# Adding the folded output bias to the residual rows: elementwise GpSimd work replaced by one accumulating DMA per step, with its semaphore counts

A Trainium2 kernel in raw Bass, reviewed for correctness before it was run.

## The reference

~~~python
import numpy as np
import jax
import jax.numpy as jnp
def _softmax(x, axis=-1):
    return jax.nn.softmax(x, axis=axis)
def _gelu(x):
    return jax.nn.gelu(x, approximate=True)
def _silu(x):
    return jax.nn.silu(x)
def _sigmoid(x):
    return jax.nn.sigmoid(x)
def _layernorm(x, axis=-1, eps=1e-05):
    m = jnp.mean(x, axis=axis, keepdims=True)
    v = jnp.var(x, axis=axis, keepdims=True)
    return (x - m) / jnp.sqrt(v + eps)
def _scatter_add(tgt, idx, src, axis=0):
    return tgt.at[idx].add(src)
def _segment_sum(src, seg, n):
    return jax.ops.segment_sum(src, seg, n)
kernel_name = 'mk_xattn_seq_d1_seqx_r2_498fbf'
def setup_inputs(seed: int=0):
    np.random.seed(seed)
    _w = jnp.asarray
    def _rec_inputs():
        import jax
        import jax.numpy as jnp
        _rk = jax.random.key(seed)
        x = -0.0003929 + 0.9999 * jax.random.normal(jax.random.fold_in(_rk, 1), (64, 256, 512), jnp.float32)
        _lenS = 256 - jax.random.randint(jax.random.fold_in(_rk, 7), (64,), 0, max(1, 256 // 4) + 1, jnp.int32)
        _lenS2 = 256 - jax.random.randint(jax.random.fold_in(_rk, 8), (64,), 0, max(1, 256 // 4) + 1, jnp.int32)
        _ctx_768P = jax.random.normal(jax.random.fold_in(_rk, 11), (64, 16, 384), jnp.float32)
        _ctx_768c = jax.random.dirichlet(jax.random.fold_in(_rk, 511), 0.3 * jnp.ones((16,), jnp.float32), (64, 256))
        _ctx_768t = jnp.einsum('bsk,bkd->bsd', _ctx_768c, _ctx_768P)
        _ctx_768t = _ctx_768t * jax.lax.rsqrt(jnp.mean(jnp.square(_ctx_768t)) + 1e-12) * 0.953939
        ctx_768 = -5.15168e-05 + 0.999825 * (_ctx_768t + 0.3 * jax.random.normal(jax.random.fold_in(_rk, 611), (64, 256, 384), jnp.float32))
        return (x, ctx_768)
    x, ctx_768 = _rec_inputs()
    def _L0_xattn_setup():
        import jax, jax.numpy as jnp
        import numpy as np
        D_TEXT, D_AUDIO, D_HID = (512, 384, 512)
        EPS = 1e-05
        def layer_norm(x, gamma, beta):
            mu = jnp.mean(x, axis=-1, keepdims=True)
            var = jnp.mean(jnp.square(x - mu), axis=-1, keepdims=True)
            return (x - mu) * jax.lax.rsqrt(var + EPS) * gamma + beta
        key = jax.random.key(seed)
        ks = jax.random.split(key, 8)
        B, L, S = (16, 512, 1024)
        def xavier(k, shape):
            bound = np.sqrt(6.0 / (shape[0] + shape[1]))
            return jax.random.uniform(k, shape, jnp.float32, -bound, bound)
        return {'H_l': jax.random.normal(ks[0], (B, L, D_TEXT), jnp.float32), 'H_a': jax.random.normal(ks[1], (B, S, D_AUDIO), jnp.float32), 'W_text': xavier(ks[2], (D_TEXT, D_HID)), 'b_text': jnp.zeros((D_HID,), jnp.float32), 'W_audio': xavier(ks[3], (D_AUDIO, D_HID)), 'b_audio': jnp.zeros((D_HID,), jnp.float32), 'W_out': xavier(ks[4], (D_HID, D_HID)), 'b_out': jnp.zeros((D_HID,), jnp.float32), 'g1': jnp.ones((D_HID,), jnp.float32), 'beta1': jnp.zeros((D_HID,), jnp.float32), 'g2': jnp.ones((D_HID,), jnp.float32), 'beta2': jnp.zeros((D_HID,), jnp.float32), 'g_out': jnp.ones((D_HID,), jnp.float32), 'beta_out': jnp.zeros((D_HID,), jnp.float32)}
    _L0_xattn_all = _L0_xattn_setup()
    _L0_xattn_in = {k: v for k, v in _L0_xattn_all.items() if k in ('W_text', 'b_text', 'W_audio', 'b_audio', 'W_out', 'b_out', 'g1', 'beta1', 'g2', 'beta2', 'g_out', 'beta_out')}
    del _L0_xattn_all
    return {'x': x, 'ctx_768': ctx_768, 'L0_xattn_W_text': _L0_xattn_in['W_text'], 'L0_xattn_b_text': _L0_xattn_in['b_text'], 'L0_xattn_W_audio': _L0_xattn_in['W_audio'], 'L0_xattn_b_audio': _L0_xattn_in['b_audio'], 'L0_xattn_W_out': _L0_xattn_in['W_out'], 'L0_xattn_b_out': _L0_xattn_in['b_out'], 'L0_xattn_g1': _L0_xattn_in['g1'], 'L0_xattn_beta1': _L0_xattn_in['beta1'], 'L0_xattn_g2': _L0_xattn_in['g2'], 'L0_xattn_beta2': _L0_xattn_in['beta2'], 'L0_xattn_g_out': _L0_xattn_in['g_out'], 'L0_xattn_beta_out': _L0_xattn_in['beta_out']}
def reference(x, ctx_768, L0_xattn_W_text, L0_xattn_b_text, L0_xattn_W_audio, L0_xattn_b_audio, L0_xattn_W_out, L0_xattn_b_out, L0_xattn_g1, L0_xattn_beta1, L0_xattn_g2, L0_xattn_beta2, L0_xattn_g_out, L0_xattn_beta_out):
    import jax
    import jax.numpy as jnp
    def _L0_xattn_ref(H_l, H_a, W_text, b_text, W_audio, b_audio, W_out, b_out, g1, beta1, g2, beta2, g_out, beta_out):
        import jax, jax.numpy as jnp
        import numpy as np
        D_TEXT, D_AUDIO, D_HID = (512, 384, 512)
        EPS = 1e-05
        def layer_norm(x, gamma, beta):
            mu = jnp.mean(x, axis=-1, keepdims=True)
            var = jnp.mean(jnp.square(x - mu), axis=-1, keepdims=True)
            return (x - mu) * jax.lax.rsqrt(var + EPS) * gamma + beta
        text_p = jnp.einsum('bld,dh->blh', H_l, W_text) + b_text
        audio_p = jnp.einsum('bsd,dh->bsh', H_a, W_audio) + b_audio
        Q = layer_norm(text_p, g1, beta1)
        K = layer_norm(audio_p, g2, beta2)
        V = audio_p
        scale = 1.0 / np.sqrt(D_HID).astype(np.float32)
        scores = jnp.einsum('blh,bsh->bls', Q, K) * scale
        alpha = jax.nn.softmax(scores, axis=-1)
        H_hyper = jnp.einsum('bls,bsh->blh', alpha, V)
        H_hyper = jnp.einsum('blh,hk->blk', H_hyper, W_out) + b_out
        return layer_norm(H_hyper + H_l, g_out, beta_out)
    x = _L0_xattn_ref(x, ctx_768, L0_xattn_W_text, L0_xattn_b_text, L0_xattn_W_audio, L0_xattn_b_audio, L0_xattn_W_out, L0_xattn_b_out, L0_xattn_g1, L0_xattn_beta1, L0_xattn_g2, L0_xattn_beta2, L0_xattn_g_out, L0_xattn_beta_out)
    return x
_drawn_inputs = setup_inputs
def setup_inputs(seed=0):
    import zlib
    import numpy as np
    out = dict(_drawn_inputs(seed))
    spreads = {'L0_xattn_b_text': (0.0, 0.506),
     'L0_xattn_b_audio': (0.0, 0.1),
     'L0_xattn_b_out': (0.0, 0.1),
     'L0_xattn_g1': (1.0, 0.2),
     'L0_xattn_beta1': (0.0, 0.502),
     'L0_xattn_g2': (1.0, 0.2),
     'L0_xattn_beta2': (0.0, 0.8),
     'L0_xattn_g_out': (1.0, 0.2),
     'L0_xattn_beta_out': (0.0, 0.1)}
    factors = {}
    for name, (base, spread) in spreads.items():
        noise = np.random.default_rng([zlib.crc32(name.encode()), seed]).standard_normal(out[name].shape)
        drawn = base * np.exp(spread * noise) if base else spread * noise
        out[name] = jnp.asarray(drawn.astype(out[name].dtype))
    for name, factor in factors.items():
        out[name] = (out[name] * factor).astype(out[name].dtype)
    return out
~~~

## The kernel before

This version passed the check below.

Parts that the change does not touch are left out, as marked.

~~~python
from contextlib import ExitStack
import numpy as np
import concourse.bass as bass
from concourse import mybir
F32 = mybir.dt.float32
F32R = mybir.dt.float32r
ALU = mybir.AluOpType
ACT = mybir.ActivationFunctionType
AX_X = mybir.AxisListType.X
P = 128
EPS = 1e-5
def cross_attention_kernel(nc, x_rows, xT, c_rows, cT, w_text, b_text, w_audio, b_audio, w_out, b_out,
                           g1, beta1, g2, beta2, g_out, beta_out, out):
    N, T, D = x_rows.shape[0], x_rows.shape[2], x_rows.shape[3]
    DC = c_rows.shape[3]
    H = w_text.shape[1]
    NB = 2
    LT = ST = T // NB
    L = S = LT * P
    DT, CT, HT = D // P, DC // P, H // P
    assert D == H == 4 * P and LT == ST == 2 and T == HT == DT and NB * L == 512 and N >= 6 and N % 2 == 0
    SCALE = float(1.0 / np.sqrt(np.float32(H)))
    with ExitStack() as stack:
        def sb(name, shape, dt=F32):
            return stack.enter_context(nc.sbuf_tensor(name, shape, dt))
        def bank(name):
            return stack.enter_context(nc.psum_tensor(name, [P, 512], F32))
        def sem(name):
            return stack.enter_context(nc.semaphore(name))
# ... lines 30 to 34 left out
        wao_hi, wao_lo = sb("wao_hi", [P, CT, H], F32R), sb("wao_lo", [P, CT, H], F32R)
        bao_row = sb("bao_row", [P, H])
        go_row, betao_row = sb("go_row", [P, H]), sb("betao_row", [P, H])
        ba_col, bt_col = sb("ba_col", [P, HT]), sb("bt_col", [P, HT])
# ... lines 39 to 45 left out
        c_hi, c_lo = sb("c_hi", [P, T, DC], F32R), sb("c_lo", [P, T, DC], F32R)
        y_rows = [sb(f"y_rows{n}", [P, T, H]) for n in range(2)]
        xT_hi, xT_lo = sb("xT_hi", [P, DT, T * P], F32R), sb("xT_lo", [P, DT, T * P], F32R)
        cT_hi, cT_lo = sb("cT_hi", [P, CT, T * P], F32R), sb("cT_lo", [P, CT, T * P], F32R)
# ... lines 50 to 65 left out
        score = [bank(f"score{b}") for b in range(NB)]
        wa_stage, wt_stage, wo_stage, waT_stage = k_cols, q_cols, y_rows[1], y_rows[0]
        wa_loaded, wo_loaded, wt_loaded = sem("wa_loaded"), sem("wo_loaded"), sem("wt_loaded")
        columns_loaded, rows_loaded = sem("columns_loaded"), sem("rows_loaded")
        x_loaded, c_loaded = sem("x_loaded"), sem("c_loaded")
        xT_loaded, cT_loaded = sem("xT_loaded"), sem("cT_loaded")
        stored = [sem(f"stored{t}") for t in range(T)]
# ... lines 73 to 102 left out
        y_scales = sem("y_scales")
        c_hi_made, c_split, x_biased = sem("c_hi_made"), sem("c_split"), sem("x_biased")
        y_scaled, y_ready = sem("y_scaled"), sem("y_ready")
        last_scaled = [sem("last_scaled_pool"), sem("last_scaled_dve")]
# ... lines 107 to 124 left out
        def _(sp):
# ... lines 126 to 131 left out
            def load_x(i, odd, t):
                sp.dma_start(y_rows[odd][:, t, :], x_rows[i, :, t, :]).then_inc(x_loaded, 16)
            sp.dma_start(wa_stage[:, 0:CT, :], w_audio.rearrange("(t p) h -> p t h", p=P)).then_inc(wa_loaded, 16)
            load_cT(0)
            columns = [(ba_col, b_audio), (bt_col, b_text), (g1_col, g1), (beta1_col, beta1),
                       (g2_col, g2), (beta2_col, beta2)]
            rows = [(bao_row, b_out), (go_row, g_out), (betao_row, beta_out)]
            for to, of in columns:
                sp.dma_start(to[:], of.rearrange("(t p) -> p t", p=P),
# ... lines 141 to 143 left out
            sp.dma_start(wo_stage[:], w_out.rearrange("(t p) h -> p t h", p=P)).then_inc(wo_loaded, 16)
            for to, of in rows:
                sp.dma_start(to[:], of.partition_broadcast(P)).then_inc(rows_loaded, 16)
            def store_y(j, odd, t):
                wait_apart(sp, y_ready, T * j + t + 1)
                sp.dma_start(out[j, :, t, :], y_rows[odd][:, t, :]).then_inc(stored[t], 16)
            def step(i, odd, first=False, last=False):
                if not isinstance(i, int) or i >= 2:
# ... lines 152 to 178 left out
            for t, by, count in ((0, 1, 1), (2, 1, 2), (1, 0, 1), (3, 1, 3)):
                sp.wait_ge(last_ready[by], count)
                sp.dma_start(out[N - 1, :, t, :], y_rows[1][:, t, :]).then_inc(stored[t], 16)
            for t in range(T):
                sp.wait_ge(stored[t], 16 * N)
        @block.tensor
        def _(pe):
# ... lines 186 to 213 left out
            def spread_rs(i, to, rs, rstd, spread):
                pe.wait_ge(rstd, i + 1)
                transposes(to, [rs[:, t:t + 1].broadcast_to([P, P]) for t in range(T)]).then_inc(spread, 1)
            def turn_p(j, b):
                pe.wait_ge(probs_made, T * j + LT * (b + 1))
                transposes(turn[b], [probs[:, LT * b + l, s * P:(s + 1) * P] for s in range(ST) for l in range(LT)]
                           ).then_inc(pT_done, 1)
            def scores(i, b, l):
                at = LT * b + l
                rows, keys = slice(at * P, (at + 1) * P), slice(b * S, (b + 1) * S)
                done = product(score[b][:, l * S:(l + 1) * S],
                               [(qT_hi[:, h, rows], qT_lo[:, h, rows], kT_hi[:, h, keys], kT_lo[:, h, keys])
                                for h in range(HT)], qT_split if at == 0 else None, HT * i)
                if l == LT - 1:
# ... lines 228 to 241 left out
            def output_part(j, t, d):
                pe.wait_ge(pc_split, CT * j + d + 1)
                rows = slice(t * P, (t + 1) * P)
                hi, lo = pcT_hi[:, d, rows], pcT_lo[:, d, rows]
                nc.tensor.matmul(wide[t][:], hi, wao_hi[:, d, :], start=(d == 0), stop=False)
                nc.tensor.matmul(wide[t][:], hi, wao_lo[:, d, :], start=False, stop=False)
# ... lines 248 to 262 left out
            def fold_bias():
                pe.wait_ge(q_centred, HT)
                for h in range(HT):
                    done = nc.tensor.matmul(wide[CT][:], ba_col[:, h:h + 1].broadcast_to([P, P]), wo_stage[:, h, :],
                                            start=(h == 0), stop=(h == HT - 1))
                done.then_inc(bao_done, 1)
# ... lines 269 to 323 left out
                scores(i, 0, 0)
                scores(i, 0, 1)
                scores(i, 1, 0)
                scores(i, 1, 1)
                if first:
                    pe.wait_ge(wao_split, CT)
                    pe.wait_ge(bao_made, 1)
            run_steps(pe, step)
            turn_p(N - 1, 0)
            pe.wait_ge(q_centred, HT * N)
            output(N - 2, T - 1)
            turn_p(N - 1, 1)
            for b in range(NB):
                for d in range(CT):
                    if b == 0 and d == 2:
                        pe.wait_ge(pT_split, NB * (N - 1) + 1)
                    probs_context(N - 1, d, range(b, b + 1))
            for t in range(T):
                output(N - 1, t)
        @block.scalar
        def _(act):
            def xT_high(i, d):
                act.wait_ge(xT_loaded, 16 * (i + 1))
                wait(act, q_done, T * i)
                nc.scalar.copy(xT_hi[:, d, :], xT_in[:, d, :]).then_inc(xT_hi_made, 1)
            def cT_high(i, d):
                act.wait_ge(cT_loaded, 16 * (i + 1))
                wait(act, k_done, T * i)
                nc.scalar.copy(cT_hi[:, d, :], cT_in[:, d, :]).then_inc(cT_hi_made, 1)
            def pT_high(j, b):
                act.wait_ge(pT_done, NB * j + b + 1)
                wait(act, pc_done, CT * j)
                nc.scalar.copy(pT_hi[:, b, :], turn[b][:]).then_inc(pT_hi_made, 1)
            def pc_high(j, d):
                act.wait_ge(pc_done, CT * j + d + 1)
                wait(act, out_done, T * j)
                of = (score[0], score[1], turn[0])[d]
                nc.scalar.copy(pcT_hi[:, d, :], of[:]).then_inc(pc_hi_made, 1)
            def centre(to, h, bias, done, i, centred, squared):
                act.wait_ge(done, HT * i + h + 1)
                nc.scalar.activation(squares[:, h, :], wide[h][:], ACT.Square, bias=bias[:, h:h + 1]).then_inc(squared, 1)
                nc.scalar.activation(to[:, h, :], wide[h][:], ACT.Identity, bias=bias[:, h:h + 1]).then_inc(centred, 1)
            def k_centre(i, h):
                wait(act, kT_split, HT * (i - 1) + h + 1)
                wait(act, q_summed, i)
                centre(k_cols, h, bac_col, k_done, i, k_centred, k_squared)
            def q_centre(i, h):
                wait(act, qT_split, HT * (i - 1) + h + 1)
                act.wait_ge(k_summed, i + 1)
                centre(q_cols, h, btc_col, q_done, i, q_centred, q_squared)
            def k_high(i, h):
                act.wait_ge(k_normed, HT * i + h + 1)
                nc.scalar.activation(kT_hi[:, h, :], k_cols[:, h, :], ACT.Identity,
                                     bias=beta2_col[:, h:h + 1]).then_inc(kT_hi_made, 1)
            def q_high(i, h):
                act.wait_ge(q_normed, HT * i + h + 1)
                nc.scalar.activation(qT_hi[:, h, :], q_cols[:, h, :], ACT.Identity,
                                     bias=beta1_col[:, h:h + 1]).then_inc(qT_hi_made, 1)
            def y_norm(j, odd, t):
                act.wait_ge(y_scales, T * j + t + 1)
                nc.scalar.activation(y_rows[odd][:, t, :], y_rows[odd][:, t, :], ACT.Identity,
                                     scale=y_sc[:, t, 0:1], bias=y_sc[:, t, 1:2]).then_inc(y_normed, 1)
            def exponentials(i, b):
                act.wait_ge(neg_max_made, NB * i + b + 1)
                wait(act, pT_done, NB * (i - 1) + b + 1)
                wait(act, sums_inverted, i)
                for l in range(LT):
                    at = LT * b + l
                    nc.scalar.activation(probs[:, at, :], score[b][:, l * S:(l + 1) * S], ACT.Exp,
                                         scale=SCALE, bias=neg_max[:, at:at + 1],
                                         accum_out=row_sum[:, at:at + 1]).then_inc(probs_made, 1)
            def wao_high(d):
                act.wait_ge(wao_done, d + 1)
                nc.scalar.copy(wao_hi[:, d, :], wide[d][:]).then_inc(wao_hi_made, 1)
            def wa_high():
                act.wait_ge(wa_mean_made, 1)
                for d in range(CT):
                    nc.scalar.activation(wa_hi[:, d, :], wa_stage[:, d, :], ACT.Identity,
                                         bias=wa_mean[:, d:d + 1]).then_inc(wa_hi_made, 1)
            def waT_copy(h):
                act.wait_ge(waT_done, h + 1)
                nc.scalar.copy(waT_stage[:, h, 0:DC], wide[h][:, 0:DC]).then_inc(waT_copied, 1)
            waT_copy(0)
            waT_copy(1)
            wa_high()
            for d in range(CT):
                cT_high(0, d)
            waT_copy(2)
            waT_copy(3)
            act.wait_ge(wa_split, CT)
            act.wait_ge(b_centred, 2)
            def step(i, odd, first=False, last=False):
                j = i - 1
                if not first:
                    pT_high(j, 0)
                k_centre(i, 0)
                if not isinstance(i, int) or i >= 2:
                    y_norm(i - 2, odd, 2)
                if not first:
                    pT_high(j, 1)
                xT_high(i, 0)
                k_centre(i, 1)
                k_centre(i, 2)
                xT_high(i, 1)
                xT_high(i, 2)
                if not isinstance(i, int) or i >= 2:
                    y_norm(i - 2, odd, 3)
                xT_high(i, 3)
                k_centre(i, 3)
                if first:
                    act.wait_ge(wt_split, DT)
                q_centre(i, 0)
                q_centre(i, 1)
                k_high(i, 0)
                k_high(i, 1)
                q_centre(i, 2)
                k_high(i, 2)
                k_high(i, 3)
                q_centre(i, 3)
                if first:
                    wao_high(0)
                    wao_high(1)
                else:
                    for d in range(CT):
                        pc_high(j, d)
                for h in range(HT):
                    q_high(i, h)
                if first:
                    wao_high(2)
                if not last:
                    cT_high(i + 1, 0)
                    cT_high(i + 1, 1)
                    cT_high(i + 1, 2)
                if not first:
                    y_norm(j, 1 - odd, 0)
                exponentials(i, 0)
                if not first:
                    y_norm(j, 1 - odd, 1)
                exponentials(i, 1)
            run_steps(act, step)
            for b in range(NB):
                pT_high(N - 1, b)
            y_norm(N - 2, 0, 2)
            for d in range(CT):
                pc_high(N - 1, d)
            y_norm(N - 2, 0, 3)
            for t in range(T):
                y_norm(N - 1, 1, t)
        @block.vector
        def _(dve):
            def low(to, whole, hi):
                return nc.vector.tensor_tensor(to, whole, hi.bitcast(F32), ALU.subtract)
            def xT_low(i, d):
                dve.wait_ge(xT_hi_made, DT * i + d + 1)
                low(xT_lo[:, d, :], xT_in[:, d, :], xT_hi[:, d, :]).then_inc(xT_split, 1)
            def cT_low(i, d):
                dve.wait_ge(cT_hi_made, CT * i + d + 1)
                low(cT_lo[:, d, :], cT_in[:, d, :], cT_hi[:, d, :]).then_inc(cT_split, 1)
            def pT_low(j, b):
                dve.wait_ge(pT_hi_made, NB * j + b + 1)
                low(pT_lo[:, b, :], turn[b][:], pT_hi[:, b, :]).then_inc(pT_split, 1)
            def pc_low(j, d):
                dve.wait_ge(pc_hi_made, CT * j + d + 1)
                of = (score[0], score[1], turn[0])[d]
                low(pcT_lo[:, d, :], of[:], pcT_hi[:, d, :]).then_inc(pc_split, 1)
            def add_square(i, paired, squared, added):
                dve.wait_ge(paired, i + 1)
                dve.wait_ge(squared, HT * i + 3)
                nc.vector.tensor_tensor(squares[:, 2, :], squares[:, 0, :], squares[:, 2, :],
                                        ALU.add).then_inc(added, 1)
            def sum_squares(i, squared, added, summed, sum_turned, before):
                wait(dve, sum_turned, before)
                dve.wait_ge(added, i + 1)
                dve.wait_ge(squared, HT * (i + 1))
                nc.vector.tensor_tensor(square_sum[:], squares[:, 2, :], squares[:, 3, :],
                                        ALU.add).then_inc(summed, 1)
            def sum_rows(i, of, turned, ssq, made):
                dve.wait_ge(turned, i + 1)
                nc.vector.reduce_sum(ssq[:], of[:].rearrange("p (t f) -> p t f", t=T), AX_X).then_inc(made, 1)
            def norm(i, h, rs, cols, gain, centred, spread, normed):
                if h == 0:
                    dve.wait_ge(spread, i + 1)
                dve.wait_ge(centred, HT * i + h + 1)
                nc.vector.scalar_tensor_tensor(out=cols[:, h, :], in0=cols[:, h, :], scalar=gain[:, h:h + 1],
                                               in1=rs[:], op0=ALU.mult, op1=ALU.mult).then_inc(normed, 1)
            def shifted_low(i, h, lo, hi, cols, shift, hi_made, split):
                dve.wait_ge(hi_made, HT * i + h + 1)
                nc.vector.scalar_tensor_tensor(out=lo[:, h, :], in0=cols[:, h, :], scalar=shift[:, h:h + 1],
                                               in1=hi[:, h, :].bitcast(F32), op0=ALU.add,
                                               op1=ALU.subtract).then_inc(split, 1)
            def k_norm(i, h):
                norm(i, h, turn[0], k_cols, g2_col, k_centred, k_rs_spread, k_normed)
            def q_norm(i, h):
                norm(i, h, turn[1], q_cols, g1_col, q_centred, q_rs_spread, q_normed)
            def k_low(i, h):
                shifted_low(i, h, kT_lo, kT_hi, k_cols, beta2_col, kT_hi_made, kT_split)
            def q_low(i, h):
                shifted_low(i, h, qT_lo, qT_hi, q_cols, beta1_col, qT_hi_made, qT_split)
            def y_sum(j, odd, t):
                dve.wait_ge(out_done, T * j + t + 1)
                dve.wait_ge(x_biased, T * j + t + 1)
                dve.wait_ge(sums_inverted, j + 1)
                rows = y_rows[odd][:, t, :]
                nc.vector.scalar_tensor_tensor(out=rows, in0=wide[t][:], scalar=row_inv[:, t:t + 1],
                                               in1=rows, op0=ALU.mult, op1=ALU.add).then_inc(y_summed, 1)
            def y_stat(j, odd, t):
                dve.wait_ge(y_summed, T * j + t + 1)
                nc.vector.bn_stats(y_bn[:, t, :], y_rows[odd][:, t, :]).then_inc(y_stats, 1)
            def y_moment(j, t):
                wait_apart(dve, y_stats, T * j + t + 1)
                nc.vector.bn_aggr(y_mv[:, t, :], y_bn[:, t, :]).then_inc(y_moments, 1)
            def maxima(i, b):
                tiles = slice(LT * b, LT * (b + 1))
                dve.wait_ge(score_done, NB * i + b + 1)
                nc.vector.reduce_max(row_max[:, tiles], score[b][:].rearrange("p (l s) -> p l s", l=LT),
                                     AX_X).then_inc(max_made, 1)
                dve.wait_ge(max_made, NB * i + b + 1)
                nc.vector.tensor_scalar(neg_max[:, tiles], row_max[:, tiles], -SCALE, None,
                                        ALU.mult).then_inc(neg_max_made, 1)
            def invert_sums(j):
                dve.wait_ge(probs_made, T * (j + 1))
                nc.vector.reciprocal(row_inv[:], row_sum[:]).then_inc(sums_inverted, 1)
            def finish_last(t):
                rows = y_rows[1][:, t, :]
                dve.wait_ge(y_normed, T * (N - 1) + t + 1)
                nc.vector.tensor_tensor(rows, rows, go_row[:], ALU.mult).then_inc(last_scaled[1], 1)
                dve.wait_ge(last_scaled[1], max(t, 1))
                nc.vector.tensor_tensor(rows, rows, betao_row[:], ALU.add).then_inc(last_ready[1], 1)
            def weights_means(of, n, mean, summed, mean_made):
                nc.vector.reduce_sum(mean[:], of[:, 0:n, :], AX_X).then_inc(summed, 1)
                dve.wait_ge(summed, 1)
                nc.vector.tensor_scalar(mean[:], mean[:], -1.0 / H, None, ALU.mult).then_inc(mean_made, 1)
            def weights_low(to_lo, to_hi, of, d, mean, hi_made, split):
                dve.wait_ge(hi_made, d + 1)
                nc.vector.scalar_tensor_tensor(out=to_lo[:, d, :], in0=of[:, d, :], scalar=mean[:, d:d + 1],
                                               in1=to_hi[:, d, :].bitcast(F32), op0=ALU.add,
                                               op1=ALU.subtract).then_inc(split, 1)
            def wao_low(d):
                dve.wait_ge(wao_hi_made, d + 1)
                low(wao_lo[:, d, :], wide[d][:], wao_hi[:, d, :]).then_inc(wao_split, 1)
            def make_bao():
                dve.wait_ge(bao_done, 1)
                dve.wait_ge(rows_loaded, 16 * 3)
                nc.vector.tensor_tensor(bao_row[:], wide[CT][:], bao_row[:], ALU.add).then_inc(bao_made, 1)
            dve.wait_ge(wa_loaded, 16)
            weights_means(wa_stage, CT, wa_mean, wa_summed, wa_mean_made)
            for d in range(CT):
                weights_low(wa_lo, wa_hi, wa_stage, d, wa_mean, wa_hi_made, wa_split)
            for d in range(CT):
                cT_low(0, d)
            dve.wait_ge(b_spread, 1)
            nc.vector.reduce_sum(b_sum[:], score[0][:, 0:2 * HT].rearrange("p (n h) -> p n h", n=2),
                                 AX_X).then_inc(b_summed, 1)
            dve.wait_ge(b_summed, 1)
            nc.vector.tensor_scalar(b_mean[:], b_sum[:], -1.0 / H, None, ALU.mult).then_inc(b_mean_made, 1)
            dve.wait_ge(b_mean_made, 1)
            for n, (to, of) in enumerate(((bac_col, ba_col), (btc_col, bt_col))):
                nc.vector.tensor_scalar(to[:], of[:], b_mean[:, n:n + 1], None, ALU.add).then_inc(b_centred, 1)
            dve.wait_ge(wt_loaded, 16)
            weights_means(wt_stage, DT, wt_mean, wt_summed, wt_mean_made)
            def step(i, odd, first=False, last=False):
                j = i - 1
                if not first:
                    invert_sums(j)
                    pT_low(j, 0)
                    pT_low(j, 1)
                xT_low(i, 0)
                if first:
                    for d in range(DT):
                        weights_low(wt_lo, wt_hi, wt_stage, d, wt_mean, wt_hi_made, wt_split)
                xT_low(i, 1)
                xT_low(i, 2)
                add_square(i, k_paired, k_squared, k_added)
                xT_low(i, 3)
                sum_squares(i, k_squared, k_added, k_summed, q_sum_turned, i)
                sum_rows(i, turn[0], k_sum_turned, k_ssq, k_ssq_made)
                k_norm(i, 0)
                k_norm(i, 1)
                k_low(i, 0)
                k_norm(i, 2)
                k_norm(i, 3)
                k_low(i, 1)
                add_square(i, q_paired, q_squared, q_added)
                k_low(i, 2)
                sum_squares(i, q_squared, q_added, q_summed, k_sum_turned, i + 1)
                k_low(i, 3)
                if not first:
                    pc_low(j, 0)
                sum_rows(i, turn[1], q_sum_turned, q_ssq, q_ssq_made)
                if not first:
                    pc_low(j, 1)
                    pc_low(j, 2)
                if first:
                    wao_low(0)
                    wao_low(1)
                q_norm(i, 0)
                q_norm(i, 1)
                q_low(i, 0)
                q_norm(i, 2)
                q_low(i, 1)
                q_norm(i, 3)
                q_low(i, 2)
                q_low(i, 3)
                if first:
                    wao_low(2)
                    make_bao()
                if not first:
                    y_sum(j, 1 - odd, 0)
                    y_sum(j, 1 - odd, 1)
                if not last:
                    cT_low(i + 1, 0)
                if not first:
                    y_stat(j, 1 - odd, 0)
                    y_stat(j, 1 - odd, 1)
                    y_moment(j, 0)
                if not last:
                    cT_low(i + 1, 1)
                if not first:
                    y_moment(j, 1)
                    y_sum(j, 1 - odd, 2)
                    if not last:
                        y_sum(j, 1 - odd, 3)
                if not last:
                    cT_low(i + 1, 2)
                maxima(i, 0)
                maxima(i, 1)
                if not first:
                    y_stat(j, 1 - odd, 2)
                    if not last:
                        y_stat(j, 1 - odd, 3)
                    y_moment(j, 2)
                    if not last:
                        y_moment(j, 3)
            run_steps(dve, step)
            pT_low(N - 1, 0)
            y_sum(N - 2, 0, 3)
            pT_low(N - 1, 1)
            dve.wait_ge(y_summed, T * (N - 1))
            invert_sums(N - 1)
            y_stat(N - 2, 0, 3)
            y_moment(N - 2, 3)
            for d in range(CT):
                pc_low(N - 1, d)
            for t in range(T):
                y_sum(N - 1, 1, t)
                y_stat(N - 1, 1, t)
                if t == 3:
                    dve.wait_ge(y_scales, T * (N - 1))
                y_moment(N - 1, t)
            for t in (0, 2, 3):
                finish_last(t)
        @block.gpsimd
        def _(pool):
            def scales(i, t, moments, mv, sc, var, rstd, made):
                at = T * i + t + 1
                wait_apart(pool, moments, at)
                nc.gpsimd.tensor_scalar(sc[:, t, 2:3], mv[:, t, 1:2], EPS, 1.0, ALU.add, ALU.mult).then_inc(var, 1)
                pool.wait_ge(var, at)
                nc.gpsimd.tensor_tensor(sc[:, t, 0:1], sc[:, t, 2:3], neg_half[:, 0:1], ALU.pow).then_inc(rstd, 1)
                wait_apart(pool, rstd, at)
                nc.gpsimd.tensor_scalar(sc[:, t, 1:2], mv[:, t, 0:1], sc[:, t, 0:1], neg_one[:, 0:1],
                                        ALU.mult, ALU.mult).then_inc(made, 1)
            def pair_squares(i, squared, paired):
                pool.wait_ge(squared, HT * i + 2)
                nc.gpsimd.tensor_tensor(squares[:, 0, :], squares[:, 0, :], squares[:, 1, :],
                                        ALU.add).then_inc(paired, 1)
            def row_rstd(i, ssq_made, ssq, ve, rs, var, rstd):
                wait_apart(pool, ssq_made, i + 1)
                nc.gpsimd.tensor_scalar(ve[:], ssq[:], 1.0 / H, EPS, ALU.mult, ALU.add).then_inc(var, 1)
                pool.wait_ge(var, i + 1)
                nc.gpsimd.tensor_tensor(rs[:], ve[:], neg_half[:], ALU.pow).then_inc(rstd, 1)
            def y_scale(j, t):
                scales(j, t, y_moments, y_mv, y_sc, y_var, y_rstd, y_scales)
            def split_c(i, t):
                if t == 0:
                    wait_apart(pool, c_loaded, 16 * (i + 1))
                    wait_apart(pool, pc_done, CT * i)
                nc.gpsimd.tensor_scalar(c_hi[:, t, :], c_kept[:, t, :], 1.0, 1.0, ALU.mult,
                                        ALU.mult).then_inc(c_hi_made, 1)
                pool.wait_ge(c_hi_made, T * i + t + 1)
                nc.gpsimd.tensor_tensor(c_lo[:, t, :], c_kept[:, t, :], c_hi[:, t, :].bitcast(F32),
                                        ALU.subtract).then_inc(c_split, 1)
            def bias_x(i, odd, t):
                if t == 0:
                    pool.wait_ge(x_loaded, 16 * T * (i + 1))
                rows = y_rows[odd][:, t, :]
                nc.gpsimd.tensor_tensor(rows, rows, bao_row[:], ALU.add).then_inc(x_biased, 1)
            def finish_y(j, odd, t):
                rows = y_rows[odd][:, t, :]
                pool.wait_ge(y_normed, T * j + t + 1)
                nc.gpsimd.tensor_tensor(rows, rows, go_row[:], ALU.mult).then_inc(y_scaled, 1)
                pool.wait_ge(y_scaled, T * j + t + 1)
                nc.gpsimd.tensor_tensor(rows, rows, betao_row[:], ALU.add).then_inc(y_ready, 1)
            def finish_last(t):
                rows = y_rows[1][:, t, :]
                pool.wait_ge(y_normed, T * (N - 1) + t + 1)
                nc.gpsimd.tensor_tensor(rows, rows, go_row[:], ALU.mult).then_inc(last_scaled[0], 1)
                pool.wait_ge(last_scaled[0], 1)
                nc.gpsimd.tensor_tensor(rows, rows, betao_row[:], ALU.add).then_inc(last_ready[0], 1)
            nc.gpsimd.memset(ident[:], 0.0).then_inc(ident_zeroed, 1)
            nc.gpsimd.memset(neg_half[:], -0.5).then_inc(ident_zeroed, 1)
            nc.gpsimd.memset(neg_one[:], -1.0).then_inc(ident_zeroed, 1)
            pool.wait_ge(ident_zeroed, 3)
            nc.gpsimd.affine_select(out=ident[:], in_=ident[:], compare_op=ALU.not_equal, fill=1.0, base=0,
                                    pattern=[[-1, P]], channel_multiplier=1).then_inc(ident_made, 1)
            nc.gpsimd.memset(ones[:], 1.0).then_inc(ident_made, 1)
            pool.wait_ge(wt_mean_made, 1)
            for d in range(DT):
                nc.gpsimd.tensor_scalar(wt_hi[:, d, :], wt_stage[:, d, :], wt_mean[:, d:d + 1], 1.0, ALU.add,
                                        ALU.mult).then_inc(wt_hi_made, 1)
            def step(i, odd, first=False, last=False):
                j = i - 1
                pair_squares(i, k_squared, k_paired)
                if not isinstance(i, int) or i >= 2:
                    finish_y(i - 2, odd, 2)
                    finish_y(i - 2, odd, 3)
                row_rstd(i, k_ssq_made, k_ssq, k_ve, k_rs, k_var, k_rstd)
                if not first:
                    bias_x(i, odd, 0)
                    bias_x(i, odd, 1)
                pair_squares(i, q_squared, q_paired)
                if not first:
                    bias_x(i, odd, 2)
                    bias_x(i, odd, 3)
                row_rstd(i, q_ssq_made, q_ssq, q_ve, q_rs, q_var, q_rstd)
                if first:
                    pool.wait_ge(bao_made, 1)
                    pool.wait_ge(wao_done, CT)
                    for t in range(T):
                        bias_x(i, odd, t)
                for t in range(T):
                    split_c(i, t)
                if not first:
                    y_scale(j, 0)
                    y_scale(j, 1)
                    finish_y(j, 1 - odd, 0)
                    y_scale(j, 2)
                    y_scale(j, 3)
                    finish_y(j, 1 - odd, 1)
            run_steps(pool, step)
            for t in (2, 3):
                finish_y(N - 2, 0, t)
            for t in range(T):
                y_scale(N - 1, t)
            finish_last(1)
_INS = ["L0_xattn_W_text", "L0_xattn_b_text", "L0_xattn_W_audio", "L0_xattn_b_audio",
        "L0_xattn_W_out", "L0_xattn_b_out", "L0_xattn_g1", "L0_xattn_beta1", "L0_xattn_g2", "L0_xattn_beta2",
        "L0_xattn_g_out", "L0_xattn_beta_out"]
def kernel(**inputs):
    import numpy as _np
    import concourse.bacc as _bacc
    from concourse import mybir as _mybir
    from concourse.bass_utils import run_bass_kernel_spmd as _run
    x = _np.asarray(inputs["x"])
    ctx = _np.asarray(inputs["ctx_768"])
    B, L, D = x.shape
    DC = ctx.shape[2]
    N, TOK = B // 2, 2 * L
    T = TOK // P
    def rows(a):
        return a.reshape(N, T, P, a.shape[2]).transpose(0, 2, 1, 3)
    def columns(a):
        return a.reshape(N, TOK, a.shape[2] // P, P).transpose(0, 3, 2, 1)
    laid_out = [("x_rows", rows(x)), ("xT", columns(x)), ("c_rows", rows(ctx)), ("cT", columns(ctx))]
    nc = _bacc.Bacc("TRN2", target_bir_lowering=False, num_devices=1)
    arrays, args = {}, []
    for name, of in laid_out + [(name, inputs[name]) for name in _INS]:
        a = _np.ascontiguousarray(of)
        arrays[f"in_{name}"] = a
        args.append(nc.dram_tensor(f"in_{name}", a.shape, _mybir.dt.from_np(a.dtype), kind="ExternalInput").ap())
    out = nc.dram_tensor("out", arrays["in_x_rows"].shape, _mybir.dt.float32, kind="ExternalOutput").ap()
    cross_attention_kernel(nc, *args, out)
    r = _run(nc, [arrays], core_ids=[0])
    y = _np.asarray(r.results[0]["out"])
    return _np.ascontiguousarray(y.transpose(0, 2, 1, 3).reshape(B, L, D))
~~~

## The change

The residual rows of x need the folded bias row `bao_row` added before the output product is summed in. Instead of four GpSimd `tensor_tensor` adds per step, the kernel issues one accumulating DMA from the GpSimd queue that adds `bao_row`, broadcast over the T row tiles, into `y_rows[odd]`. This takes 512-column adds off the GpSimd engine and off the SBUF interfaces it shares with VectorE. The semaphore `x_biased` now counts 16 per step, and `y_sum` waits for `16 * (j + 1)`.

~~~diff
--- before.py
+++ after.py
@@ -520,9 +520,9 @@
             def q_low(i, h):
                 shifted_low(i, h, qT_lo, qT_hi, q_cols, beta1_col, qT_hi_made, qT_split)
             def y_sum(j, odd, t):
                 dve.wait_ge(out_done, T * j + t + 1)
-                dve.wait_ge(x_biased, T * j + t + 1)
+                dve.wait_ge(x_biased, 16 * (j + 1))
                 dve.wait_ge(sums_inverted, j + 1)
                 rows = y_rows[odd][:, t, :]
                 nc.vector.scalar_tensor_tensor(out=rows, in0=wide[t][:], scalar=row_inv[:, t:t + 1],
                                                in1=rows, op0=ALU.mult, op1=ALU.add).then_inc(y_summed, 1)
@@ -702,13 +702,12 @@
                                         ALU.mult).then_inc(c_hi_made, 1)
                 pool.wait_ge(c_hi_made, T * i + t + 1)
                 nc.gpsimd.tensor_tensor(c_lo[:, t, :], c_kept[:, t, :], c_hi[:, t, :].bitcast(F32),
                                         ALU.subtract).then_inc(c_split, 1)
-            def bias_x(i, odd, t):
-                if t == 0:
-                    pool.wait_ge(x_loaded, 16 * T * (i + 1))
-                rows = y_rows[odd][:, t, :]
-                nc.gpsimd.tensor_tensor(rows, rows, bao_row[:], ALU.add).then_inc(x_biased, 1)
+            def bias_x(i, odd):
+                wait_apart(pool, x_loaded, 16 * T * (i + 1))
+                nc.gpsimd.dma_start(y_rows[odd][:], bao_row[:].rearrange("p (o h) -> p o h", o=1).broadcast_to([P, T, H]),
+                                    accum_op=ALU.add).then_inc(x_biased, 16)
             def finish_y(j, odd, t):
                 rows = y_rows[odd][:, t, :]
                 pool.wait_ge(y_normed, T * j + t + 1)
                 nc.gpsimd.tensor_tensor(rows, rows, go_row[:], ALU.mult).then_inc(y_scaled, 1)
@@ -738,20 +737,15 @@
                     finish_y(i - 2, odd, 2)
                     finish_y(i - 2, odd, 3)
                 row_rstd(i, k_ssq_made, k_ssq, k_ve, k_rs, k_var, k_rstd)
                 if not first:
-                    bias_x(i, odd, 0)
-                    bias_x(i, odd, 1)
+                    bias_x(i, odd)
                 pair_squares(i, q_squared, q_paired)
-                if not first:
-                    bias_x(i, odd, 2)
-                    bias_x(i, odd, 3)
                 row_rstd(i, q_ssq_made, q_ssq, q_ve, q_rs, q_var, q_rstd)
                 if first:
                     pool.wait_ge(bao_made, 1)
                     pool.wait_ge(wao_done, CT)
-                    for t in range(T):
-                        bias_x(i, odd, t)
+                    bias_x(i, odd)
                 for t in range(T):
                     split_c(i, t)
                 if not first:
                     y_scale(j, 0)
~~~

## The check

The check is the build for the chip, then a run in the instruction-level simulator with its race detector on. The run must end, and the outputs must be finite and agree with the reference within bounds. The ways it can end:

A. it passes
B. a data race: two accesses to the same memory (SBUF, PSUM or DRAM) that nothing orders, a PSUM bank conflict among them
C. a semaphore race: a wait that different increments can meet, or an increment or clear that is not ordered with a wait and can change what the wait sees
D. deadlock or hang: instructions wait on each other for ever, whether the build finds the cycle, the simulator stops, or the run times out
E. NaN or inf turns up in an output or on the way
F. wrong values: finite, but they differ from the reference by more than the check allows
G. a read of memory that was never written or still holds another tile's data, or an access out of bounds
H. the build refuses the kernel: no space, an operand or instruction that the hardware rules do not allow, or a check of the builder such as low-precision accumulation
I. the chip stops the program with an error

## The review, before the run

**Totals on `x_biased`.** `bias_x` now runs once per step, N = 32 times, giving 512 increments. The largest wait is in `y_sum(N - 1, 1, t)`: 16 * 32 = 512. Totals match, and every wait can be reached.

**Which DMA meets each wait.** This is the doubtful place. The old adds were in program order on one engine, so count `T * j + t + 1` named one add. DMAs carry no such order. The Trainium skill's DMA page says the 16 engines finish independently, and that two DMAs in flight on one semaphore can fill each other's count.

The question is whether DMA j is known complete before DMA j+1 is issued.
- The only visible waiter on `x_biased` is `y_sum`. `y_sum(j, ...)` runs in VectorE's step j+1, after all four `q_norm(j+1, h)`.
- `q_norm` at h = 0 waits on `q_rs_spread`, which PE produces after `q_rstd`. GpSimd makes `q_rstd` in `row_rstd(i, q_ssq_made, ...)`.
- In GpSimd's step j+1, `bias_x(i, odd)` comes before that `row_rstd`. So DMA j+1 is always issued before VectorE reaches the wait for DMA j.

Other paths that might order them:
- `wait_apart(pool, x_loaded, 16 * T * (i + 1))` covers the x load of step j+1. That load reuses the buffer of j-1, so it follows the store of y(j-1) and proves only `x_biased` for j-1.
- `row_rstd` for K in step j+1 depends on VectorE work after `y_sum(j-1)`, which again proves only j-1.
- `finish_y(i - 2, odd, 2)` in step j+1 concerns y(j-1).

With numbers: `bias_x(0)` is issued in GpSimd's step 0, after both `row_rstd` calls and before the `split_c` calls, and `bias_x(1)` in the middle of step 1. `y_sum(0, 0, 0)` then waits for 16. By the waits alone, both DMAs may be outstanding, and 16 can come from DMA 1 or from a mixture. The same holds for 32, 48 and so on. In simulated time DMA 0 should finish long before, so values would look right. A detector that follows ordering should still object.

The rest of the kernel avoids this pattern. There is one `stored[t]` semaphore per row tile. x loads share `x_loaded` but are waited for as a full group of four. A pair of semaphores chosen by `odd` would repair it: `bias_x(j+2)` does follow the `y_sum(j)` wait, through the store and reload of that buffer.

**Data in `y_rows[odd]`.** The x load precedes the DMA through `x_loaded`. The earlier store precedes the load on the SP queue's wait chain. VectorE's in-place `y_sum` is ordered only by the `x_biased` wait above, so a wrong attribution could also be reported as a data race.

**`bao_row`.** VectorE writes it in `make_bao`. GpSimd does `pool.wait_ge(bao_made, 1)` before the first bias DMA, and nothing rewrites it. Safe.

**Deadlock.** The full `x_loaded` count was already required at t = 0 in the same place, so the new wait adds no cycle. `y_sum` at t = 0 now needs all four tiles, but the DMA needs nothing from VectorE's later work.

**Operand rules.** The DMA is issued from GpSimd, where the skill's DMA page places accumulation. Both sides are fp32, so there is no cast. Partitions are in dim 0, the destination names each element once, and a repeated source is allowed. Shapes are [128, 4, 512] on both sides, and each row run is contiguous. Descriptor counts are small. Some risk remains in how the builder accepts an SBUF-to-SBUF accumulate.

**Numerics and initial contents.** It is the same fp32 add of the same numbers. `y_rows` is fully loaded before it is accumulated into.

**Least trust:** `dve.wait_ge(x_biased, 16 * (j + 1))` against two bias DMAs in flight on one semaphore.

Chances: A 0.20, B 0.08, C 0.60, D 0.02, E 0.01, F 0.02, G 0.01, H 0.05, I 0.01.

Forecast: C

## The result

The version failed with a semaphore race.

~~~text
SemaphoreRace: DVE (I-3078) waits for semaphore $188 x_biased >= 16, which can be met by Pool (I-3802) (incremented it to 16) and also by Pool (I-3826) (incremented it to 32): on hardware the wait may pass after either.
~~~

## The repair

A later version passed the same check. Against the failing version:

~~~diff
--- before.py
+++ after.py
@@ -699,18 +699,19 @@
                     wait_apart(pool, c_loaded, 16 * (i + 1))
                     wait_apart(pool, pc_done, CT * i)
                 nc.gpsimd.tensor_scalar(c_hi[:, t, :], c_kept[:, t, :], 1.0, 1.0, ALU.mult,
                                         ALU.mult).then_inc(c_hi_made, 1)
                 pool.wait_ge(c_hi_made, T * i + t + 1)
                 nc.gpsimd.tensor_tensor(c_lo[:, t, :], c_kept[:, t, :], c_hi[:, t, :].bitcast(F32),
                                         ALU.subtract).then_inc(c_split, 1)
             def bias_x(i, odd):
                 wait_apart(pool, x_loaded, 16 * T * (i + 1))
+                wait_apart(pool, x_biased, 16 * i)
                 nc.gpsimd.dma_start(y_rows[odd][:], bao_row[:].rearrange("p (o h) -> p o h", o=1).broadcast_to([P, T, H]),
                                     accum_op=ALU.add).then_inc(x_biased, 16)
             def finish_y(j, odd, t):
                 rows = y_rows[odd][:, t, :]
                 pool.wait_ge(y_normed, T * j + t + 1)
                 nc.gpsimd.tensor_tensor(rows, rows, go_row[:], ALU.mult).then_inc(y_scaled, 1)
                 pool.wait_ge(y_scaled, T * j + t + 1)
                 nc.gpsimd.tensor_tensor(rows, rows, betao_row[:], ALU.add).then_inc(y_ready, 1)
             def finish_last(t):
~~~

## Why

**The fault.** Every step's bias DMA increments one semaphore, and nothing makes one step's DMA wait for the previous one:

`nc.gpsimd.dma_start(y_rows[odd][:], ..., accum_op=ALU.add).then_inc(x_biased, 16)`

VectorE then relies on the count to name a particular DMA: `dve.wait_ge(x_biased, 16 * (j + 1))`. That holds only if DMA j+1 cannot increment before DMA j has finished.

In the earlier version the increments came from GpSimd `tensor_tensor` instructions on one engine, and that version passed. A DMA leaves the engine's instruction order once it has been issued. The change kept the single cumulative count but lost the order that gave it meaning.

**The message, counted out.** A wait for 16 on `x_biased` is `16 * (j + 1)` with j = 0, so I-3078 is one of the `y_sum(0, ..., t)` waits. The message does not say which t. `bias_x` runs once per step and adds 16, so the increment to 16 is step 0's DMA and the increment to 32 is step 1's.

The order of events is:
1. In step 0, GpSimd issues `bias_x(0)` after `pool.wait_ge(bao_made, 1)`.
2. In step 1, GpSimd issues `bias_x(1)` between the two `row_rstd` calls. Its only wait is on `x_loaded`, which says nothing about DMA 0.
3. GpSimd's second `row_rstd` in step 1 produces `q_rstd`. PE's `spread_rs` waits for it, and `q_norm(1, 0)` on VectorE waits for the spread.
4. VectorE reaches `y_sum(0, ..., 0)` only after its `q_norm` calls.

DMA 1 is therefore always issued before VectorE asks for 16, and no wait on the way proves that DMA 0 is complete. Either DMA's increments can satisfy the wait, which is what the tool says. The arrangement repeats in every later step.

**The repair.** One line removes the fault:

`wait_apart(pool, x_biased, 16 * i)`

Before issuing DMA i, GpSimd now waits until all i earlier DMAs have delivered their full 16. For DMA 1 that means 16, which only DMA 0 can have supplied. By the same argument at each step, the count cannot reach `16 * (j + 1)` until DMA j is done, so `y_sum`'s wait names DMA j.

This is a cure. It adds the missing order between the two DMAs and therefore guarantees what `y_sum` reads. It adds no cycle, because an issued DMA waits for nothing further, and the repaired version passed.

**What the repair leaves as it was.** The `y_sum` wait is the same in the repaired version. So are the `x_loaded` wait, the broadcast source, `accum_op=ALU.add` and the placement of `bias_x`. Since the repaired version passes with them, none is refused or gives wrong values there.

**Not settled.** No run shows whether the failing version's values would have been wrong, or whether the wait costs any time. The body of `wait_apart` is left out above. The alternative in the review, two semaphores chosen by `odd`, is not run.

## On a chip

It could do harm: the Trainium skill's DMA page reports that on trn2, with two DMAs in flight on one semaphore, a wait passed before the earlier DMA had landed, because the later DMA's early engine completions filled the count. Here `y_sum` could then read rows without the bias, or the accumulate's late write could replace its result, giving wrong numbers with no error. The code issues DMA j much earlier than DMA j+1, so the overlap may be rare; no chip run is shown.

## The review in hindsight

The review named the fault and chose the right letter. The deciding step was the trace of GpSimd's program order against VectorE's: "DMA j+1 is always issued before VectorE reaches the wait for DMA j". It then looked for some other path that would prove DMA j complete, and found that each one reaches back only to j-1.

Its numbers, a wait for 16 with both `bias_x(0)` and `bias_x(1)` possibly outstanding, are those in the tool's message. It also separated likely timing from order, saying that values would look right and a detector should still object.

It proposed a pair of semaphores. The shown repair keeps the single semaphore and makes the issuer wait for the previous count, which is smaller. The chance it left for the builder refusing an SBUF-to-SBUF accumulate was not borne out: the repaired version issues the same DMA and passes.

## What to carry to other kernels

When an engine instruction that increments a semaphore is replaced by a DMA, check again every wait that counts on it: a cumulative count names one DMA only if the next one cannot be issued until that count is reached. Find the earliest point where DMA k+1 can be issued and look for a wait before it that proves DMA k complete. If there is none, let the issuer wait for the previous full count, as the repair here does, or give each DMA in flight its own semaphore. Matching totals do not show this fault.
